# A change to a kernel

A Trainium2 kernel in raw Bass. Each change is traced through the code before it is run; then its result is given, and at the end why.

## The inputs

From the reference program:

~~~python
kernel_name = 'mk_xattn_seq_d4_seqx_r4_80d237'
~~~

The reference program's inputs, by name, type and shape:

~~~text
x: float32 [4, 512, 512]
ctx_2048: float32 [4, 512, 512]
mask_Bx1xSxS2_ff0: float32 [4, 1, 512, 512]
mask_1x1xSxS2_fc1: float32 [1, 1, 512, 512]
mask_Bx1xSxS2_ff1: float32 [4, 1, 512, 512]
L0_xattn_Wq: float32 [512, 512]
L0_xattn_bq: float32 [512]
L0_xattn_Wk: float32 [512, 128]
L0_xattn_bk: float32 [128]
L0_xattn_Wv: float32 [512, 128]
L0_xattn_bv: float32 [128]
L0_xattn_Wo: float32 [512, 512]
L0_xattn_bo: float32 [512]
L0_xattn_gamma: float32 [512]
L0_xattn_beta: float32 [512]
L1_xattn_ln1_s: float32 [512]
L1_xattn_ln1_b: float32 [512]
L1_xattn_w_qkv: float32 [512, 1536]
L1_xattn_b_qkv: float32 [1536]
L1_xattn_w_ao: float32 [512, 512]
L1_xattn_b_ao: float32 [512]
L1_xattn_ln2_s: float32 [512]
L1_xattn_ln2_b: float32 [512]
L1_xattn_w_q: float32 [512, 512]
L1_xattn_b_q: float32 [512]
L1_xattn_w_kv: float32 [512, 1024]
L1_xattn_b_kv: float32 [1024]
L1_xattn_w_co: float32 [512, 512]
L1_xattn_b_co: float32 [512]
L1_xattn_ln3_s: float32 [512]
L1_xattn_ln3_b: float32 [512]
L1_xattn_w1: float32 [512, 2048]
L1_xattn_b1: float32 [2048]
L1_xattn_w2: float32 [2048, 512]
L1_xattn_b2: float32 [512]
L2_xattn_ln1_w: float32 [512]
L2_xattn_ln1_b: float32 [512]
L2_xattn_ln2_w: float32 [512]
L2_xattn_ln2_b: float32 [512]
L2_xattn_maa_x: float32 [512]
L2_xattn_maa_w1: float32 [512, 160]
L2_xattn_maa_w2: float32 [5, 32, 512]
L2_xattn_maa_stack: float32 [1, 5, 512]
L2_xattn_time_decay: float32 [512]
L2_xattn_td_w1: float32 [512, 64]
L2_xattn_td_w2: float32 [64, 512]
L2_xattn_u: float32 [32, 16, 1]
L2_xattn_Wr: float32 [512, 512]
L2_xattn_Wk: float32 [512, 512]
L2_xattn_Wv: float32 [512, 512]
L2_xattn_Wg: float32 [512, 512]
L2_xattn_Wo: float32 [512, 512]
L2_xattn_gn_w: float32 [512]
L2_xattn_gn_b: float32 [512]
L2_xattn_ffn_maa_k: float32 [512]
L2_xattn_ffn_maa_r: float32 [512]
L2_xattn_Wfk: float32 [512, 512]
L2_xattn_Wfr: float32 [512, 512]
L2_xattn_Wfv: float32 [512, 512]
L3_xattn_ln1_w: float32 [512]
L3_xattn_ln1_b: float32 [512]
L3_xattn_ln2_w: float32 [512]
L3_xattn_ln2_b: float32 [512]
L3_xattn_maa_x: float32 [512]
L3_xattn_maa_w1: float32 [512, 160]
L3_xattn_maa_w2: float32 [5, 32, 512]
L3_xattn_maa_stack: float32 [5, 512]
L3_xattn_time_decay: float32 [512]
L3_xattn_decay_w1: float32 [512, 64]
L3_xattn_decay_w2: float32 [64, 512]
L3_xattn_faaaa: float32 [32, 16]
L3_xattn_Wr: float32 [512, 512]
L3_xattn_Wk: float32 [512, 512]
L3_xattn_Wv: float32 [512, 512]
L3_xattn_Wg: float32 [512, 512]
L3_xattn_Wo: float32 [512, 512]
L3_xattn_gn_w: float32 [512]
L3_xattn_gn_b: float32 [512]
L3_xattn_ffn_maa_k: float32 [512]
L3_xattn_ffn_maa_r: float32 [512]
L3_xattn_ffn_Wk: float32 [512, 512]
L3_xattn_ffn_Wr: float32 [512, 512]
L3_xattn_ffn_Wv: float32 [512, 512]
~~~

## The kernel

This version passes the check below. Parts that the changes do not touch are left out, as marked.

~~~python
from contextlib import ExitStack
import concourse.bass as bass
from concourse import mybir
F32 = mybir.dt.float32
F32R = mybir.dt.float32r
ALU = mybir.AluOpType
ACT = mybir.ActivationFunctionType
AX = mybir.AxisListType
P = 128
B, L, H = 4, 512, 512
C = H // P
FFN = 4
WSLOTS = 3
RING = 3
RING0 = 4
OBANK = 7
LAG = 2
PSLOTS = LAG + 1
# ... lines 19 to 22 left out
for _layer in (2, 3):
    VECTORS += [f'{n}_{_layer}' for n in RWKV_VECTORS]
# ... lines 25 to 31 stand in the diff
SMALL_MAA, SMALL_TD1, SMALL_TD2 = 0, C * 160, C * 224
HEADS = 8
# ... lines 34 to 37 left out
    def reach(self, *label):
        self.count += 1
        assert label not in self.marks, label
        self.marks[label] = self.count
        return self.sem, 1
    def when(self, *label):
        return self.sem, (self.known[label] if self.known is not None else 1)
class Ring:
    def __init__(self, known):
        self.labels, self.known = [], known
    def take(self, *label):
        self.labels.append(label)
        n = len(self.labels) - 1
        return RING0 + n % RING, self.labels[n - RING] if n >= RING else None
    def bank(self, *label):
        return RING0 + (self.known[label] if self.known is not None else 0) % RING
SIGNALS = ['tile_ready', 'scores_ready', 'context_ready', 'mlp_ready', 'vb_ready', 'reduced',
           'act_emptied', 'dve_emptied', 'exp_done', 'act_done', 'scores_taken', 'dve_done', 'inverse_done',
           'pool_done', 'normalised']
LOADS = ['x_in', 'xT_in', 'ctx_in', 'rows_in', 'mask0_in', 'mask1_in', 'mask2_in', 's0_in', 'stack0', 'stack1', 'out_done']
def build(nc, a, known, samples=B):
# ... lines 59 to 68 left out
    ctxT, at = place('ctxT', [P, C, L], at)
    wring, at = place('wring', [P, WSLOTS, C * H], at)
    maskA, at = place('maskA', [P, C, L], at)
    maskB, at = place('maskB', [P, C, L], at)
# ... lines 73 to 82 left out
    stats, at = place('stats', [P, C, 6], at)
    moments, at = place('moments', [P, C, 2], at)
    rstd, at = place('rstd', [P, C], at)
    varep, at = place('varep', [P, C], at)
    minus_half, at = place('minus_half', [P, 32], at)
    top_common = at
    rows, at = place('rows', [P, NROWS, H], at)
    srcT, at = place('srcT', [P, C, L], at)
    v1, at = place('v1', [P, C, H], at)
    v0, _ = place('v0', [P, C, 8, 32], at - 8192)
    oT, at = place('oT', [P, C, L], at)
    probs, at = place('probs', [P, PSLOTS, C, L], at)
    xn, _ = place('xn', [P, C, H], at - 4 * PSLOTS * C * L)
    pT, at = place('pT', [P, 4, C, L], at)
    hidden, _ = place('hidden', [P, 2, C, L], at - 4 * 4 * C * L)
    qstack, at = place('qstack', [96, 2, 4, L], at, F32R)
    kstack, at = place('kstack', [96, 2, 4, L], at, F32R)
# ... lines 100 to 109 left out
    xn2, _ = place('xn2', [P, C, H], at - 16 * C * L)
# ... lines 111 to 133 left out
    with ExitStack() as stack:
        ps = stack.enter_context(nc.psum_tensor('ps', [P, 8, 512], F32))
        sems = {n: stack.enter_context(nc.semaphore(n)) for n in SIGNALS + LOADS + [f'w{i}' for i in range(WSLOTS)]}
        setup_in = stack.enter_context(nc.semaphore('setup_in'))
        sig = {n: Signal(sems[n], (known or {}).get(n)) for n in SIGNALS}
        ring = Ring((known or {}).get('ring'))
        S = sig
        tile_ready, act_emptied, dve_emptied = S['tile_ready'], S['act_emptied'], S['dve_emptied']
        act_done, dve_done, pool_done = S['act_done'], S['dve_done'], S['pool_done']
# ... lines 143 to 162 left out
        def evac_wait(pe, label):
            if label in (act_emptied.known or {}):
                pe.wait_ge(*act_emptied.when(*label))
            else:
                pe.wait_ge(*dve_emptied.when(*label))
        def take(pe, *label):
            bank, before = ring.take(*label)
            if before is not None:
                evac_wait(pe, before)
            return ps[:, bank, :]
        uses = {b: n for n, b in enumerate(BLOCKS)}
        def weights(name):
            return wring[:, uses[name] % WSLOTS, :]
        def w_wait(pe, name):
            n = uses[name]
            pe.wait_ge(sems[f'w{n % WSLOTS}'], 16 * (n // WSLOTS + 1))
        loaded = [0]
        def load_weights(sp, upto, freed):
            while loaded[0] <= uses[upto]:
                n = loaded[0]
                if n >= WSLOTS:
# ... lines 184 to 190 stand in the diff
            LAST[f'up_{i}'] = ('up', i, 3)
        for l in (2, 3):
            LAST |= {f'small_{l}': ('decay', l, 3), f'maa2_{l}': ('mix', l, 'g', 3), f'k_{l}': ('kp', l, 3),
                     f'r_{l}': ('rp', l, 3), f'v_{l}': ('vp', l, 3), f'g_{l}': ('gp', l, 3), f'o_{l}': ('wo', l, 3),
                     f'fk_{l}': ('fk', l, 3), f'fr_{l}': ('fr', l, 3), f'fv_{l}': ('fv', l, 3)}
        def freed(name):
# ... lines 197 to 231 stand in the diff
                for t in range(C):
                    wait(pe, c, t)
                    m = nc.tensor.transpose(tile[:, t * P:(t + 1) * P], src[:, t, c * P:(c + 1) * P],
# ... lines 235 to 243 left out
                act.wait_ge(*tile_ready.when('lnT', tag, c))
# ... lines 245 to 264 left out
                return hi[:, idx, :], lo[:, idx, :]
        cross_src = ctxT
# ... lines 267 to 320 stand in the diff
                                pe.wait_ge(*S['normalised'].when(t, m, qc))
# ... lines 322 to 348 stand in the diff
            return stack_counts[(A.tag, g)]
        totals = [0, 0]
        for A in (A0, A1, A2):
# ... lines 352 to 354 left out
        def sp_stack(sp, A, g):
            t, s = A.tag, sems[f'stack{g % 2}']
            def copy(out, in_):
                return sp.dma_start(out.bitcast(F32), in_.bitcast(F32))
            if g >= 2:
                sp.wait_ge(*S['scores_ready'].when(t, 4 * (g - 2) + 3, C - 1))
            elif t > 0:
                sp.wait_ge(*S['scores_ready'].when(t - 1, (31 if t == 1 else 15), C - 1))
            if A.shared:
                if g == 0:
                    for j in range(4):
                        sp.wait_ge(*pool_done.when('qlo', t, j))
                    sp.wait_ge(*pool_done.when('klo', t, 0))
            else:
                sp.wait_ge(*pool_done.when('qlo', t, g))
                sp.wait_ge(*pool_done.when('klo', t, g))
            for part, (q, k) in enumerate(((hi, hi), (lo, hi), (hi, lo))):
                r = part * A.hd
                if A.shared:
                    copy(qstack[r:r + 16, g % 2, :, :], q[16 * g:16 * g + 16, 0:4, :]).then_inc(s, 16)
                    copy(kstack[r:r + 16, g % 2, 0, :], (khi0 if k is hi else klo0)[16 * g:16 * g + 16, :]).then_inc(s, 16)
                else:
                    for i in range(4):
                        copy(qstack[r:r + 32, g % 2, i, :], q[32 * i:32 * i + 32, A.qi(g), :]).then_inc(s, 16)
                        copy(kstack[r:r + 32, g % 2, i, :], k[32 * i:32 * i + 32, A.ki(g), :]).then_inc(s, 16)
        def act_split(act, A, kind, g):
            t = A.tag
            label = ('k', t) if kind == 'k' and A.shared else (kind, t, g)
            act.wait_ge(*tile_ready.when(*label))
            prev = last_split.get(kind)
            if prev is not None:
                act.wait_ge(*pool_done.when(*prev))
            last_split[kind] = (f'{kind}lo', t, g)
            s = 0 if kind == 'q' else 1
            bias = scaled[:, t * C + g:t * C + g + 1] if kind == 'q' else col(A.bk, g)
            nc.scalar.activation(split[:, s, :], ps[:, ring.bank(*label), :], ACT.Identity, bias=bias,
                                 scale=A.scale if kind == 'q' else 1.0).then_inc(*act_emptied.reach(*label))
            if not A.shared and g >= 2:
                act.wait_ge(sems[f'stack{g % 2}'], stack_total(A, g - 2))
            act.wait_ge(*act_emptied.when(*label))
            nc.scalar.activation(A.parts(kind, g)[0], split[:, s, :], ACT.Copy).then_inc(*act_done.reach(f'{kind}hi', t, g))
        last_split = {}
        def pool_split(pool, A, kind, g):
            t, s = A.tag, 0 if kind == 'q' else 1
            high, low = A.parts(kind, g)
            pool.wait_ge(*act_done.when(f'{kind}hi', t, g))
            nc.gpsimd.tensor_tensor(low, split[:, s, :], high.bitcast(F32), ALU.subtract)\
                .then_inc(*pool_done.reach(f'{kind}lo', t, g))
        def act_attention(act, A):
            t = A.tag
# ... lines 405 to 425 stand in the diff
                act.wait_ge(*S['scores_taken'].when(t, n, qc) if A.shared else dve_done.when('sm', t, n, qc))
# ... lines 427 to 456 stand in the diff
                    if tc == 0:
                        dve.wait_ge(*pool_done.when('v0', 'clear'))
                    for par in range(2):
                        o = v0[:, tc, :, :].rearrange('p (g two) d -> p two g d', two=2)[:, par, :, 16 * par:16 * par + 16]
                        i0 = tile[:, 0:128].rearrange('p (g two d) -> p two g d', two=2, d=16)[:, par, :, :]
                        i1 = rows[:, A.rowbv, 0:128].rearrange('p (g two d) -> p two g d', two=2, d=16)[:, par, :, :]
                        ins = nc.vector.tensor_tensor(o, i0, i1, ALU.add)
                    ins.then_inc(*dve_emptied.reach('v', t, tc))
# ... lines 465 to 470 stand in the diff
            def inverse(n):
                for qc in range(C):
                    dve.wait_ge(*S['exp_done'].when(t, n, qc))
# ... lines 474 to 477 left out
                    dve.wait_ge(*tile_ready.when('pT', t, n - PSLOTS, C - 1))
            def add_max(n, qc):
                s = n % PSLOTS
                if A.shared:
                    dve.wait_ge(*S['scores_ready'].when(t, n, qc))
                    src, other, fin = ps[:, qc, :], A.mask[:, qc, :], S['scores_taken'].reach(t, n, qc)
                else:
                    dve.wait_ge(*S['scores_taken'].when(t, n, qc))
                    src, other, fin = probs[:, s, qc, :], neg[:, qc, :], dve_done.reach('sm', t, n, qc)
# ... lines 487 to 493 left out
            for n in range(A.heads + LAG):
# ... lines 495 to 497 left out
                if A.shared:
                    for qc in range(C):
                        if n < A.heads:
                            add_max(n, qc)
                        if qc == 1 and 0 < n <= A.heads:
                            inverse(n - 1)
# ... lines 504 to 510 stand in the diff
                    for step in ('m0', 'm1', 'a0', 'i', 'm2', 'a1', 'm3', 'a2', 'a3'):
                        if step == 'i' and 0 < n <= A.heads:
                            inverse(n - 1)
                        if step[0] == 'm' and n < A.heads:
# ... lines 515 to 525 stand in the diff
                nc.gpsimd.tensor_tensor(x[:, tc, :], x[:, tc, :], rows[:, row, :], ALU.add)\
                    .then_inc(*pool_done.reach('biased', t, tc))
        def pool_attention(pool, A):
# ... lines 529 to 545 stand in the diff
                    nc.gpsimd.tensor_scalar(p, p, row_inv[:, (n - 1) % PSLOTS, qc:qc + 1], 1.0, ALU.mult, ALU.mult)\
                        .then_inc(*S['normalised'].reach(t, n - 1, qc))
        def pool_neg(pool, A):
# ... lines 549 to 551 left out
            ins = None
            for qc in range(C):
                ins = nc.gpsimd.tensor_scalar(neg[:, qc, :], A.mask[:, qc, :], -1.0, 10000.0, ALU.add, ALU.mult)
# ... lines 555 to 558 left out
        def pe_rwkv(pe, l):
# ... lines 560 to 574 left out
            for name in MIXES:
                f = MIX_ROW[name]
                r, part = (32 * f, 0) if f < 4 else (0, 1)
# ... lines 578 to 658 left out
                to_N(pe, take(pe, 'wo', l, tc), weights(f'o_{l}'), gated, tc, fin=tile_ready.reach('wo', l, tc))
# ... lines 660 to 670 left out
            w_wait(pe, f'fv_{l}')
            for c in range(C):
                pe.wait_ge(*act_done.when('kk', l, c))
# ... lines 674 to 680 stand in the diff
                    if c == 0:
                        dve.wait_ge(*pool_done.when('prev', tag))
                    nc.vector.tensor_tensor(sx[:, c, :], xa[:, c, 0:L], xa[:, c, 1:L + 1], ALU.subtract)\
# ... lines 684 to 750 left out
            def heads(ap):
# ... lines 752 to 770 left out
            for c in range(C):
                dve.wait_ge(*act_emptied.when('gnT', l, c))
# ... lines 773 to 793 stand in the diff
                act.wait_ge(*tile_ready.when('z', l, part))
                nc.scalar.activation(z[0:rows_, part, :], ps[0:rows_, ring.bank('z', l, part), :], ACT.Tanh)\
                    .then_inc(*act_emptied.reach('z', l, part))
# ... lines 797 to 845 left out
            for c in range(C):
# ... lines 847 to 850 left out
                nc.scalar.activation(mix[:, 3, c, :], mix[:, 3, c, :], ACT.Square).then_inc(*act_done.reach('kk', l, c))
            for tc in range(C):
                act.wait_ge(*tile_ready.when('fr', l, tc))
# ... lines 854 to 864 stand in the diff
                    m = mix[:, MIX_AT[name], c, :]
                    nc.gpsimd.tensor_tensor(m, m, xa[:, c, 1:L + 1], ALU.add).then_inc(*pool_done.reach('mix', l, name, c))
# ... lines 867 to 874 left out
            for tc in range(C):
                pool.wait_ge(*dve_done.when('gsq', l, tc))
                nc.gpsimd.tensor_scalar(gsq[:, tc, :], gsq[:, tc, :], 1.0 / HS, 1e-5, ALU.mult, ALU.add)\
                    .then_inc(*pool_done.reach('gvar', l, tc))
# ... lines 879 to 886 stand in the diff
                def _(pool):
                    for s in sems.values():
                        nc.gpsimd.sem_clear(s)
            with nc.Block() as block:
                @block.tensor
                def _(pe):
# ... lines 893 to 907 stand in the diff
                            pe.wait_ge(*act_emptied.when('up', i, c))
                        for tc in range(C):
                            for fc in range(C):
# ... lines 911 to 916 stand in the diff
                        up(i)
                        down(i - 1)
                    down(FFN - 1)
                    for l in (2, 3):
                        pe_rwkv(pe, l)
                @block.scalar
                def _(act):
# ... lines 924 to 929 stand in the diff
                    for i in range(FFN):
                        for c in range(C):
                            act.wait_ge(*tile_ready.when('up', i, c))
                            if i >= 2:
                                act.wait_ge(*S['mlp_ready'].when(f'down_{i - 2}'))
                            nc.scalar.activation(hidden[:, i % 2, c, :], ps[:, ring.bank('up', i, c), :],
                                                 ACT.Gelu_apprx_tanh, bias=col(f'b1_{i}', c))\
                                .then_inc(*act_emptied.reach('up', i, c))
                    for l in (2, 3):
                        act_rwkv(act, l)
# ... lines 940 to 988 stand in the diff
                    pool_norm(pool, 'ln3', 1e-5)
                    pool.wait_ge(sems['rows_in'], 48)
# ... lines 991 to 993 left out
                @block.sync
# ... lines 995 to 1026 stand in the diff
                    for l in (2, 3):
                        load_weights(sp, f'fv_{l}', freed)
                    fin = dve_done.when('x', 3, C - 1)
# ... lines 1030 to 1041 left out
def _arrays(v):
# ... lines 1043 to 1055 left out
    k2, w2 = np.split(g('w_kv'), 2, 1)
# ... lines 1057 to 1112 left out
~~~

## The check

Each version is built for the chip and then run in the instruction-level simulator with its race detector on. The run must end, and the outputs must be finite and agree with the reference within bounds. A version can fail by a data race, a semaphore race, a deadlock, NaN or inf, wrong values, a read of memory that it has not written, or a refusal by the build. The simulator fills memory that was never written with NaN and refuses most reads of bytes that still belong to an earlier tile.

## Change 1, to the kernel above

~~~diff
--- before.py
+++ after.py
@@ -25,7 +25,7 @@
 COL = {n: C * k for k, n in enumerate(VECTORS)}
 ROWS = {0: ['bv', 'bo', 'gamma', 'beta'], 1: ['bv', 'b_ao', 'bv2', 'b_co', 'b2']}
 NROWS = 4
-BLOCKS = ['kv0', 'q0', 'o0', 'v1', 'q1', 'k1', 'o1', 'v2', 'q2', 'k2', 'o2',
+BLOCKS = ['kv0', 'q0', 'o0', 'q1', 'k1', 'v1', 'o1', 'k2', 'v2', 'q2', 'o2',
           'up_0', 'up_1', 'down_0', 'up_2', 'down_1', 'up_3', 'down_2', 'down_3']
 for _layer in (2, 3):
     BLOCKS += [f'{n}_{_layer}' for n in ('small', 'maa2', 'k', 'r', 'v', 'g', 'o', 'fk', 'fr', 'fv')]
@@ -184,7 +184,7 @@
                     sp.wait_ge(*freed(BLOCKS[n - WSLOTS]))
                 sp.dma_start(wring[:, n % WSLOTS, :], a['blocks'][n]).then_inc(sems[f'w{n % WSLOTS}'], 16)
                 loaded[0] += 1
-        LAST = {'kv0': ('k', 0), 'q0': ('q', 0, 3), 'o0': ('out', 0, 3),
+        LAST = {'kv0': ('v', 0, 3), 'q0': ('q', 0, 3), 'o0': ('out', 0, 3),
                 'v1': ('v', 1, 3), 'q1': ('q', 1, 3), 'k1': ('k', 1, 3), 'o1': ('out', 1, 3),
                 'v2': ('v', 2, 3), 'q2': ('q', 2, 3), 'k2': ('k', 2, 3), 'o2': ('out', 2, 3)}
         for i in range(FFN):
@@ -197,35 +197,46 @@
             if name.startswith('down'):
                 return S['mlp_ready'].when(name)
             return tile_ready.when(*LAST[name])
-        def to_T(pe, tile, w, src, oc, rows_=P, width=H, base_=0, fin=None):
+        def to_T(pe, tile, w, src, oc, base_=0, fin=None, fcs=range(C), ready=None):
+            for fc in fcs:
+                if ready is not None:
+                    ready(fc)
+                m = nc.tensor.matmul(tile, w[:, base_ + fc * H + oc * P:base_ + fc * H + (oc + 1) * P],
+                                     src[:, fc, :], start=(fc == 0), stop=(fc == C - 1))
+            if C - 1 in fcs:
+                m.then_inc(*fin)
+        def to_N(pe, tile, w, src, tc, n=H, base_=0, fin=None, ready=None):
             for fc in range(C):
-                m = nc.tensor.matmul(tile[0:rows_, :], w[:, base_ + fc * width + oc * P:base_ + fc * width + oc * P + rows_],
-                                     src[:, fc, :], start=(fc == 0), stop=(fc == C - 1))
-            m.then_inc(*fin)
-        def to_N(pe, tile, w, src, tc, n=H, base_=0, fin=None):
-            for fc in range(C):
+                if ready is not None:
+                    ready(fc)
                 m = nc.tensor.matmul(tile[:, 0:n], src[:, fc, tc * P:(tc + 1) * P],
                                      w[:, fc * H + base_:fc * H + base_ + n], start=(fc == 0), stop=(fc == C - 1))
             m.then_inc(*fin)
-        def dve_norm(dve, tag, ready, out, version):
-            for tc in range(C):
-                if ready is not None:
-                    ready(dve, tc)
-                nc.vector.bn_stats(stats[:, tc, :], x[:, tc, :]).then_inc(*dve_done.reach('stats', tag, tc))
-            for tc in range(C):
-                dve.wait_ge(*dve_done.when('stats', tag, tc))
-                nc.vector.bn_aggr(moments[:, tc, :], stats[:, tc, :]).then_inc(*dve_done.reach('moments', tag, tc))
-            dve.wait_ge(*pool_done.when('rstd', tag))
-            for tc in range(C):
-                nc.vector.tensor_scalar(out[:, tc, :], x[:, tc, :], moments[:, tc, 0:1], rstd[:, tc:tc + 1],
-                                        ALU.subtract, ALU.mult).then_inc(*dve_done.reach('xn', tag, tc))
+        def dve_stats(dve, tag, tc):
+            nc.vector.bn_stats(stats[:, tc, :], x[:, tc, :]).then_inc(*dve_done.reach('stats', tag, tc))
+            dve.wait_ge(*dve_done.when('stats', tag, tc))
+            nc.vector.bn_aggr(moments[:, tc, :], stats[:, tc, :]).then_inc(*dve_done.reach('moments', tag, tc))
+        def dve_normalise(dve, tag, tc, out):
+            dve.wait_ge(*pool_done.when('rstd', tag, tc))
+            nc.vector.tensor_scalar(out[:, tc, :], x[:, tc, :], moments[:, tc, 0:1], rstd[:, tc:tc + 1],
+                                    ALU.subtract, ALU.mult).then_inc(*dve_done.reach('xn', tag, tc))
+        def dve_norm(dve, tag, out, before, after=None):
+            for tc in range(C + 1):
+                if tc < C:
+                    before(tc)
+                    dve_stats(dve, tag, tc)
+                if tc > 0:
+                    dve_normalise(dve, tag, tc - 1, out)
+                    if after is not None:
+                        after(tc - 1)
         def pool_norm(pool, tag, eps):
-            pool.wait_ge(*dve_done.when('moments', tag, C - 1))
-            nc.gpsimd.tensor_scalar(varep[:, :], moments[:, :, 1], 1.0, eps, ALU.mult, ALU.add)\
-                .then_inc(*pool_done.reach('varep', tag))
-            pool.wait_ge(*pool_done.when('varep', tag))
-            nc.gpsimd.tensor_tensor(rstd[:, :], varep[:, :], minus_half[:, 0:C], ALU.pow)\
-                .then_inc(*pool_done.reach('rstd', tag))
+            for tc in range(C):
+                pool.wait_ge(*dve_done.when('moments', tag, tc))
+                nc.gpsimd.tensor_scalar(varep[:, tc:tc + 1], moments[:, tc, 1:2], 1.0, eps, ALU.mult, ALU.add)\
+                    .then_inc(*pool_done.reach('varep', tag, tc))
+                pool.wait_ge(*pool_done.when('varep', tag, tc))
+                nc.gpsimd.tensor_tensor(rstd[:, tc:tc + 1], varep[:, tc:tc + 1], minus_half[:, 0:1], ALU.pow)\
+                    .then_inc(*pool_done.reach('rstd', tag, tc))
         def pe_turn(pe, tag, src, what, wait, matrix=None):
             for c in range(C):
                 tile = take(pe, what, tag, c)
@@ -267,54 +278,74 @@
         A0 = Attention(0, 16, 8, 128, 'kv0', 128, 'q0', 'kv0', 0, cross_src, 'o0', 0, 'bk0', 0.25, maskA, 0, 1)
         A1 = Attention(1, 32, 4, 512, 'v1', 0, 'q1', 'k1', 0, srcT, 'o1', 1, 'bk1', 32.0 ** -0.5, maskB, 0, 1)
         A2 = Attention(2, 32, 4, 512, 'v2', 0, 'q2', 'k2', 0, cross_src, 'o2', 2, 'bk2', 32.0 ** -0.5, maskA, 2, 3)
-        def pe_q(pe, A, g):
-            to_T(pe, take(pe, 'q', A.tag, g), weights(A.qblk), srcT, g, fin=tile_ready.reach('q', A.tag, g))
-        def pe_k(pe, A, g):
+        def pe_q(pe, A, g, fcs=range(C), tile=None, ready=None):
+            tile = take(pe, 'q', A.tag, g) if tile is None else tile
+            to_T(pe, tile, weights(A.qblk), srcT, g, fcs=fcs, ready=ready, fin=tile_ready.reach('q', A.tag, g) if C - 1 in fcs else None)
+            return tile
+        def pe_k(pe, A, g, fcs=range(C), tile=None, ready=None):
             label = ('k', A.tag) if A.shared else ('k', A.tag, g)
-            to_T(pe, take(pe, *label), weights(A.kblk), A.src, 0 if A.shared else g, base_=A.koff,
-                 fin=tile_ready.reach(*label))
+            tile = take(pe, *label) if tile is None else tile
+            to_T(pe, tile, weights(A.kblk), A.src, 0 if A.shared else g, base_=A.koff, fcs=fcs, ready=ready,
+                 fin=tile_ready.reach(*label) if C - 1 in fcs else None)
+            return tile
+        def pe_values(pe, A):
+            w_wait(pe, A.vblk)
+            for tc in range(C):
+                to_N(pe, take(pe, 'v', A.tag, tc), weights(A.vblk), A.src, tc, n=A.vcols, base_=A.voff,
+                     fin=tile_ready.reach('v', A.tag, tc))
+        def pe_queries(pe, A):
+            w_wait(pe, A.qblk)
+            if A.tag == 0:
+                pe.wait_ge(sems['xT_in'], 16)
+            for g in range(4 if A.shared else 2):
+                pe_q(pe, A, g, ready=(lambda fc: pe.wait_ge(*act_emptied.when('lnT', f'ln{A.tag}', fc))) if A.tag > 0 and g == 0 else None)
         def pe_attention(pe, A):
             t = A.tag
-            w_wait(pe, A.vblk)
-            if A.src is ctxT and t == 0:
+            if t == 0:
+                w_wait(pe, A.kblk)
                 pe.wait_ge(sems['ctx_in'], 16)
+                pe_k(pe, A, 0)
+                pe_queries(pe, A)
+                pe_values(pe, A)
             if t == 1:
-                pe.wait_ge(*act_emptied.when('lnT', 'ln1', C - 1))
-            for tc in range(C):
-                to_N(pe, take(pe, 'v', t, tc), weights(A.vblk), A.src, tc, n=A.vcols, base_=A.voff,
-                     fin=tile_ready.reach('v', t, tc))
-            if A.shared:
-                pe_k(pe, A, 0)
-            w_wait(pe, A.qblk)
-            if t == 0:
-                pe.wait_ge(sems['xT_in'], 16)
-            if t == 2:
-                pe.wait_ge(*act_emptied.when('lnT', 'ln2', C - 1))
-            for g in range(4 if A.shared else 1):
-                pe_q(pe, A, g)
-            if not A.shared:
+                pe_queries(pe, A)
                 w_wait(pe, A.kblk)
                 pe_k(pe, A, 0)
-            for n in range(A.heads + LAG):
+                pe_k(pe, A, 1)
+                pe_values(pe, A)
+            if t == 2:
+                pe_queries(pe, A)
+            part = None
+            for n in range(A.heads + LAG + 1):
                 g, i = divmod(n, 4)
-                if n < A.heads:
-                    if i == 0:
-                        pe.wait_ge(sems[f'stack{g % 2}'], stack_total(A, g))
-                    for qc in range(C):
+                m = n - LAG
+                mg, mi = divmod(m, 4)
+                vg = mg - 1
+                first, final = (vg % 2 == 0, vg % 2 == 1) if A.shared else (True, True)
+                if n < A.heads and i == 0:
+                    pe.wait_ge(sems[f'stack{g % 2}'], stack_total(A, g))
+                for kc in range(C):
+                    if n < A.heads:
                         if n >= 1:
-                            pe.wait_ge(*S['scores_taken'].when(t, n - 1, qc))
-                        m = nc.tensor.matmul(ps[:, qc, :], qstack[0:A.kt, g % 2, i, qc * P:(qc + 1) * P],
-                                             kstack[0:A.kt, g % 2, 0 if A.shared else i, :], start=True, stop=True)
-                        m.then_inc(*S['scores_ready'].reach(t, n, qc))
-                    if not A.shared and g + 1 < A.groups:
-                        if i == 0:
-                            pe_q(pe, A, g + 1)
-                        if i == 1:
-                            pe_k(pe, A, g + 1)
-                m = n - LAG
-                if m >= 0:
-                    mg, mi = divmod(m, 4)
-                    for kc in range(C):
+                            pe.wait_ge(*S['scores_taken'].when(t, n - 1, kc))
+                        nc.tensor.matmul(ps[:, kc, :], qstack[0:A.kt, g % 2, i, kc * P:(kc + 1) * P],
+                                         kstack[0:A.kt, g % 2, 0 if A.shared else i, :], start=True, stop=True)\
+                            .then_inc(*S['scores_ready'].reach(t, n, kc))
+                    if m >= 0 and mi == 0 and vg >= 0:
+                        if kc == 0:
+                            if first and vg > 0:
+                                pe.wait_ge(*act_done.when('context', t, (vg // 2 if A.shared else vg) - 1))
+                            if vg == 0:
+                                for tc in range(C):
+                                    pe.wait_ge(*dve_emptied.when('v', t, tc))
+                        for h in range(4):
+                            evac_wait(pe, ('pT', t, 4 * vg + h, kc))
+                        for h in range(4):
+                            lhs = v0[:, kc, vg, :] if A.shared else v1[:, kc, (4 * vg + h) * 32:(4 * vg + h + 1) * 32]
+                            ins = nc.tensor.matmul(ps[32 * h:32 * h + 32, OBANK, :], lhs, pT[:, h, kc, :],
+                                                   start=(kc == 0 and first), stop=(kc == C - 1 and final))
+                        ins.then_inc(*S['context_ready'].reach(t, vg, kc))
+                    if 0 <= m < A.heads:
                         tile = take(pe, 'pT', t, m, kc)
                         for qc in range(C):
                             if kc == 0:
@@ -322,27 +353,12 @@
                             ins = nc.tensor.transpose(tile[:, qc * P:(qc + 1) * P],
                                                       probs[:, m % PSLOTS, qc, kc * P:(kc + 1) * P], ident[:, :])
                         ins.then_inc(*tile_ready.reach('pT', t, m, kc))
-                    if mi == 3:
-                        first, final = (mg % 2 == 0, mg % 2 == 1) if A.shared else (True, True)
-                        if first and mg > 0:
-                            pe.wait_ge(*act_done.when('context', t, (mg // 2 if A.shared else mg) - 1))
-                        if mg == 0:
-                            for tc in range(C):
-                                pe.wait_ge(*dve_emptied.when('v', t, tc))
-                        for h in range(4):
-                            for kc in range(C):
-                                evac_wait(pe, ('pT', t, 4 * mg + h, kc))
-                        for kc in range(C):
-                            for h in range(4):
-                                lhs = v0[:, kc, mg, :] if A.shared else v1[:, kc, (4 * mg + h) * 32:(4 * mg + h + 1) * 32]
-                                ins = nc.tensor.matmul(ps[32 * h:32 * h + 32, OBANK, :], lhs, pT[:, h, kc, :],
-                                                       start=(kc == 0 and first), stop=(kc == C - 1 and final))
-                        ins.then_inc(*S['context_ready'].reach(t, mg))
+                    if not A.shared and g + 2 < A.groups and kc < 2 and i < 2:
+                        part = (pe_q, pe_k)[i](pe, A, g + 2, fcs=(2 * kc, 2 * kc + 1), tile=None if kc == 0 else part)
             w_wait(pe, A.oblk)
-            for c in range(C):
-                pe.wait_ge(*act_done.when('context', t, c))
-            for tc in range(C):
-                to_N(pe, take(pe, 'out', t, tc), weights(A.oblk), oT, tc, fin=tile_ready.reach('out', t, tc))
+            for tc in range(C):
+                to_N(pe, take(pe, 'out', t, tc), weights(A.oblk), oT, tc, fin=tile_ready.reach('out', t, tc),
+                     ready=(lambda fc: pe.wait_ge(*act_done.when('context', t, fc))) if tc == 0 else None)
         nstack = {0: 6, 1: 24}
         stack_counts = {}
         def stack_total(A, g):
@@ -405,21 +421,19 @@
             if t == 1:
                 act.wait_ge(sems['stack0'], stack_total(A0, 6))
                 act.wait_ge(sems['stack1'], stack_total(A0, 7))
-            if t == 2:
-                act.wait_ge(sems['stack0'], stack_total(A1, 2))
-                act.wait_ge(sems['stack1'], stack_total(A1, 3))
             if A.shared:
                 act_split(act, A, 'k', 0)
-            for g in range(4 if A.shared else 1):
+            for g in range(4 if A.shared else 2):
                 act_split(act, A, 'q', g)
-            if not A.shared:
+            if t == 1:
                 act_split(act, A, 'k', 0)
+                act_split(act, A, 'k', 1)
             def empty(m, kc):
                 if A.owner[kc] != 'a':
                     return
                 act.wait_ge(*tile_ready.when('pT', t, m, kc))
                 if m >= 4:
-                    act.wait_ge(*S['context_ready'].when(t, m // 4 - 1))
+                    act.wait_ge(*S['context_ready'].when(t, m // 4 - 1, kc))
                 nc.scalar.activation(pT[:, m % 4, kc, :], ps[:, ring.bank('pT', t, m, kc), :], ACT.Copy)\
                     .then_inc(*act_emptied.reach('pT', t, m, kc))
             def exp(n, qc):
@@ -427,30 +441,29 @@
                 p = probs[:, n % PSLOTS, qc, :]
                 nc.scalar.activation(p, p, ACT.Exp, bias=row_max[:, n % PSLOTS, qc:qc + 1], scale=-1.0,
                                      accum_out=row_sum[:, n % PSLOTS, qc:qc + 1]).then_inc(*S['exp_done'].reach(t, n, qc))
-            for n in range(A.heads + LAG):
+            for n in range(A.heads + LAG + 1):
                 g, i = divmod(n, 4)
                 m = n - LAG
-                if n < A.heads and not A.shared and g + 1 < A.groups:
-                    if i == 0:
-                        act_split(act, A, 'q', g + 1)
-                    if i == 1:
-                        act_split(act, A, 'k', g + 1)
-                for step in ('e0', 'e1', 'x0', 'e2', 'x1', 'e3', 'x2', 'x3'):
-                    if step[0] == 'e' and m >= 0:
+                if m >= 5 and (m - 1) % 4 == 0 and (not A.shared or (m // 4) % 2 == 0):
+                    vg = m // 4 - 1
+                    c = vg // 2 if A.shared else vg
+                    act.wait_ge(*S['context_ready'].when(t, vg, C - 1))
+                    nc.scalar.activation(oT[:, c, :], ps[:, OBANK, :], ACT.Copy).then_inc(*act_done.reach('context', t, c))
+                for step in ('e0', 'e1', 'x0', 's', 'e2', 'x1', 'e3', 'x2', 'x3'):
+                    if step == 's' and not A.shared and g + 2 < A.groups and i < 2:
+                        act_split(act, A, 'qk'[i], g + 2)
+                    if step[0] == 'e' and 0 <= m < A.heads:
                         empty(m, int(step[1]))
                     if step[0] == 'x' and n < A.heads:
                         exp(n, int(step[1]))
-                if m >= 0 and m % 4 == 3 and (not A.shared or (m // 4) % 2 == 1):
-                    c = m // 8 if A.shared else m // 4
-                    act.wait_ge(*S['context_ready'].when(t, m // 4))
-                    nc.scalar.activation(oT[:, c, :], ps[:, OBANK, :], ACT.Copy).then_inc(*act_done.reach('context', t, c))
-        def dve_attention(dve, A):
+            c = C - 1
+            act.wait_ge(*S['context_ready'].when(t, A.groups - 1, C - 1))
+            nc.scalar.activation(oT[:, c, :], ps[:, OBANK, :], ACT.Copy).then_inc(*act_done.reach('context', t, c))
+        def dve_values(dve, A, tiles):
             t = A.tag
-            if t == 0:
-                dve.wait_ge(sems['rows_in'], 16)
-            if t == 1:
-                dve.wait_ge(sems['rows_in'], 32)
-            for tc in range(C):
+            if t < 2:
+                dve.wait_ge(sems['rows_in'], 16 * (t + 1))
+            for tc in tiles:
                 dve.wait_ge(*tile_ready.when('v', t, tc))
                 tile = ps[:, ring.bank('v', t, tc), :]
                 if A.shared:
@@ -465,6 +478,10 @@
                 else:
                     nc.vector.tensor_tensor(v1[:, tc, :], tile, rows[:, A.rowbv, :], ALU.add)\
                         .then_inc(*dve_emptied.reach('v', t, tc))
+        def dve_attention(dve, A):
+            t = A.tag
+            if t < 2:
+                dve_values(dve, A, range(C))
             dve.wait_ge(sems['mask%d_in' % t], 16)
             if t > 0:
                 dve.wait_ge(*pool_done.when('neg', t))
@@ -504,7 +521,7 @@
                         if m >= 0 and A.owner[qc] == 'd':
                             dve.wait_ge(*tile_ready.when('pT', t, m, qc))
                             if m >= 4:
-                                dve.wait_ge(*S['context_ready'].when(t, m // 4 - 1))
+                                dve.wait_ge(*S['context_ready'].when(t, m // 4 - 1, qc))
                             nc.vector.tensor_copy(pT[:, m % 4, qc, :], ps[:, ring.bank('pT', t, m, qc), :])\
                                 .then_inc(*dve_emptied.reach('pT', t, m, qc))
                 else:
@@ -515,11 +532,12 @@
                             times_mask(n, int(step[1]))
                         if step[0] == 'a' and n < A.heads:
                             add_max(n, int(step[1]))
-            dve.wait_ge(*pool_done.when('biased', t, C - 1))
-            for tc in range(C):
-                dve.wait_ge(*tile_ready.when('out', t, tc))
-                nc.vector.tensor_tensor(x[:, tc, :], ps[:, ring.bank('out', t, tc), :], x[:, tc, :], ALU.add)\
-                    .then_inc(*dve_emptied.reach('out', t, tc))
+        def residual(dve, t, tc):
+            dve.wait_ge(*pool_done.when('biased', t, tc))
+            dve.wait_ge(*tile_ready.when('out', t, tc))
+            nc.vector.tensor_tensor(x[:, tc, :], ps[:, ring.bank('out', t, tc), :], x[:, tc, :], ALU.add)\
+                .then_inc(*dve_emptied.reach('out', t, tc))
+            dve.wait_ge(*dve_emptied.when('out', t, tc))
         def pool_bias(pool, t, row, before):
             for tc in range(C):
                 before(pool, tc)
@@ -529,17 +547,18 @@
             t = A.tag
             if A.shared:
                 pool_split(pool, A, 'k', 0)
-            for g in range(4 if A.shared else 1):
+            for g in range(4 if A.shared else 2):
                 pool_split(pool, A, 'q', g)
-            if not A.shared:
+            if t == 1:
                 pool_split(pool, A, 'k', 0)
+                pool_split(pool, A, 'k', 1)
             for n in range(1, A.heads + 1):
                 g, i = divmod(n - 1, 4)
-                if not A.shared and g + 1 < A.groups:
-                    if i == 0:
-                        pool_split(pool, A, 'q', g + 1)
+                if not A.shared and g + 2 < A.groups:
                     if i == 1:
-                        pool_split(pool, A, 'k', g + 1)
+                        pool_split(pool, A, 'q', g + 2)
+                    if i == 2:
+                        pool_split(pool, A, 'k', g + 2)
                 pool.wait_ge(*S['inverse_done'].when(t, n - 1))
                 for qc in range(C):
                     p = probs[:, (n - 1) % PSLOTS, qc, :]
@@ -674,7 +693,6 @@
             for tc in range(C):
                 to_N(pe, take(pe, 'fv', l, tc), weights(f'fv_{l}'), mix[:, 3], tc, fin=tile_ready.reach('fv', l, tc))
         def dve_rwkv(dve, l):
-            dve_norm(dve, f'a{l}', None, xn2, l)
             def shift_mix(tag, mixes):
                 for c in range(C):
                     dve.wait_ge(*act_emptied.when('lnT', tag, c))
@@ -773,21 +791,27 @@
                 dve.wait_ge(*act_emptied.when('gp', l, c))
                 nc.vector.tensor_tensor(gated[:, c, :], squared[:, c, :], gT[:, c, :], ALU.mult)\
                     .then_inc(*dve_done.reach('gated', l, c))
-            for tc in range(C):
+            def add_wo(tc):
                 dve.wait_ge(*tile_ready.when('wo', l, tc))
                 nc.vector.tensor_tensor(x[:, tc, :], ps[:, ring.bank('wo', l, tc), :], x[:, tc, :], ALU.add)\
                     .then_inc(*dve_emptied.reach('wo', l, tc))
-            dve_norm(dve, f'f{l}', lambda e, tc: e.wait_ge(*dve_emptied.when('wo', l, tc)), xn2, l)
+                dve.wait_ge(*dve_emptied.when('wo', l, tc))
+            dve_norm(dve, f'f{l}', xn2, add_wo)
             shift_mix(f'f{l}', ((1, 'ffn_k', 'xk2'), (2, 'ffn_r', 'xr2')))
-            for tc in range(C):
+            def add_ffn(tc):
                 dve.wait_ge(*act_emptied.when('fr', l, tc))
                 dve.wait_ge(*tile_ready.when('fv', l, tc))
                 nc.vector.tensor_tensor(recT[:, tc, :], ps[:, ring.bank('fv', l, tc), :], gT[:, tc, :], ALU.mult)\
                     .then_inc(*dve_emptied.reach('fv', l, tc))
-            for tc in range(C):
                 dve.wait_ge(*dve_emptied.when('fv', l, tc))
                 nc.vector.tensor_tensor(x[:, tc, :], x[:, tc, :], recT[:, tc, :], ALU.add)\
                     .then_inc(*dve_done.reach('x', l, tc))
+                dve.wait_ge(*dve_done.when('x', l, tc))
+            if l == 2:
+                dve_norm(dve, 'a3', xn2, add_ffn)
+            else:
+                for tc in range(C):
+                    add_ffn(tc)
         def act_rwkv(act, l):
             act_norm(act, f'a{l}', xa, f'ln1_w_{l}', f'ln1_b_{l}', shift=1)
             for part, rows_ in enumerate((128, 32)):
@@ -854,11 +878,10 @@
                 nc.scalar.activation(gT[:, tc, :], ps[:, ring.bank('fr', l, tc), :], ACT.Sigmoid)\
                     .then_inc(*act_emptied.reach('fr', l, tc))
         def pool_rwkv(pool, l):
-            def previous(tag, token, before):
-                before(pool)
+            def previous(tag, token):
                 nc.gpsimd.tensor_copy(xa[:, :, 0:1], ctxT[:, :, token:token + 1]).then_inc(*pool_done.reach('prev', tag))
-            previous(f'a{l}', 1, lambda e: e.wait_ge(*dve_done.when('moments', f'a{l}', C - 1)))
             pool_norm(pool, f'a{l}', 1e-5)
+            previous(f'a{l}', 1)
             for name in MIXES:
                 for c in range(C):
                     pool.wait_ge(*dve_emptied.when('mix', l, name, c))
@@ -879,8 +902,8 @@
                 pool.wait_ge(*pool_done.when('gvar', l, tc))
                 nc.gpsimd.tensor_tensor(ginv[:, tc, :], gsq[:, tc, :], minus_half[:, 0:32], ALU.pow)\
                     .then_inc(*pool_done.reach('ginv', l, tc))
-            previous(f'f{l}', 0, lambda e: e.wait_ge(*dve_done.when('moments', f'f{l}', C - 1)))
             pool_norm(pool, f'f{l}', 1e-5)
+            previous(f'f{l}', 0)
         with nc.Fori(0, samples) as b:
             with nc.Block() as block:
                 @block.gpsimd
@@ -893,15 +916,18 @@
                     pe_attention(pe, A0)
                     pe_norm_turn(pe, 'ln1', xn)
                     pe_attention(pe, A1)
+                    w_wait(pe, A2.kblk)
+                    pe_k(pe, A2, 0)
+                    pe_k(pe, A2, 1)
+                    pe_values(pe, A2)
                     pe_norm_turn(pe, 'ln2', xn)
                     pe_attention(pe, A2)
                     pe_norm_turn(pe, 'ln3', xn)
-                    for c in range(C):
-                        pe.wait_ge(*act_emptied.when('lnT', 'ln3', c))
                     def up(i):
                         w_wait(pe, f'up_{i}')
                         for c in range(C):
-                            to_T(pe, take(pe, 'up', i, c), weights(f'up_{i}'), srcT, c, fin=tile_ready.reach('up', i, c))
+                            to_T(pe, take(pe, 'up', i, c), weights(f'up_{i}'), srcT, c, fin=tile_ready.reach('up', i, c),
+                                 ready=(lambda fc: pe.wait_ge(*act_emptied.when('lnT', 'ln3', fc))) if (i, c) == (0, 0) else None)
                     def down(i):
                         w_wait(pe, f'down_{i}')
                         for c in range(C):
@@ -911,6 +937,8 @@
                                 m = nc.tensor.matmul(ps[:, tc, :], hidden[:, i % 2, fc, tc * P:(tc + 1) * P],
                                                      weights(f'down_{i}')[:, fc * H:(fc + 1) * H],
                                                      start=(i == 0 and fc == 0), stop=(i == FFN - 1 and fc == C - 1))
+                            if i == FFN - 1 and tc < C - 1:
+                                m.then_inc(*S['mlp_ready'].reach('tile', tc))
                         m.then_inc(*S['mlp_ready'].reach(f'down_{i}'))
                     up(0)
                     for i in range(1, FFN):
@@ -924,6 +952,10 @@
                     act_attention(act, A0)
                     act_norm(act, 'ln1', srcT, 'ln1_s', 'ln1_b')
                     act_attention(act, A1)
+                    act.wait_ge(sems['stack0'], stack_total(A1, 2))
+                    act.wait_ge(sems['stack1'], stack_total(A1, 3))
+                    act_split(act, A2, 'k', 0)
+                    act_split(act, A2, 'k', 1)
                     act_norm(act, 'ln2', srcT, 'ln2_s', 'ln2_b')
                     act_attention(act, A2)
                     act_norm(act, 'ln3', srcT, 'ln3_s', 'ln3_b')
@@ -940,49 +972,52 @@
                 @block.vector
                 def _(dve):
                     dve_attention(dve, A0)
-                    dve_norm(dve, 'ln0', lambda e, tc: e.wait_ge(*dve_emptied.when('out', 0, tc)), xn, 0)
-                    for tc in range(C):
+                    def affine(tc):
                         dve.wait_ge(*dve_done.when('xn', 'ln0', tc))
                         nc.vector.tensor_tensor(xn[:, tc, :], xn[:, tc, :], rows[:, 2, :], ALU.mult)\
                             .then_inc(*dve_done.reach('gamma', tc))
-                    for tc in range(C):
                         dve.wait_ge(*dve_done.when('gamma', tc))
                         nc.vector.tensor_tensor(x[:, tc, :], xn[:, tc, :], rows[:, 3, :], ALU.add)\
                             .then_inc(*dve_done.reach('x', 0, tc))
-                    dve_norm(dve, 'ln1', lambda e, tc: e.wait_ge(*dve_done.when('x', 0, tc)), xn, 1)
+                        dve.wait_ge(*dve_done.when('x', 0, tc))
+                        dve_stats(dve, 'ln1', tc)
+                    dve_norm(dve, 'ln0', xn, lambda tc: residual(dve, 0, tc), affine)
+                    for tc in range(C):
+                        dve_normalise(dve, 'ln1', tc, xn)
                     dve_attention(dve, A1)
-                    dve_norm(dve, 'ln2', lambda e, tc: e.wait_ge(*dve_emptied.when('out', 1, tc)), xn, 2)
+                    dve_norm(dve, 'ln2', xn, lambda tc: residual(dve, 1, tc))
+                    dve_values(dve, A2, range(C))
                     dve_attention(dve, A2)
-                    dve_norm(dve, 'ln3', lambda e, tc: e.wait_ge(*dve_emptied.when('out', 2, tc)), xn, 3)
-                    dve.wait_ge(*S['mlp_ready'].when(f'down_{FFN - 1}'))
-                    dve.wait_ge(*pool_done.when('biased', 'mlp', C - 1))
-                    for tc in range(C):
+                    dve_norm(dve, 'ln3', xn, lambda tc: residual(dve, 2, tc))
+                    def add_mlp(tc):
+                        dve.wait_ge(*(S['mlp_ready'].when('tile', tc) if tc < C - 1 else S['mlp_ready'].when(f'down_{FFN - 1}')))
+                        dve.wait_ge(*pool_done.when('biased', 'mlp', tc))
                         nc.vector.tensor_tensor(x[:, tc, :], ps[:, tc, :], x[:, tc, :], ALU.add)\
                             .then_inc(*dve_done.reach('x', 1, tc))
-                    for tc in range(C):
                         dve.wait_ge(*dve_done.when('x', 1, tc))
+                    dve_norm(dve, 'a2', xn2, add_mlp)
                     nc.vector.tensor_copy(pick[:, :].rearrange('p (j h i) -> p j h i', j=HS, h=HEADS),
                                           ident[:, :].rearrange('p (h j) -> p j h', h=HEADS).unsqueeze(3)
                                           .to_broadcast([P, HS, HEADS, HS])).then_inc(*dve_done.reach('pick'))
                     dve.wait_ge(*dve_done.when('pick'))
                     dve_rwkv(dve, 2)
-                    for tc in range(C):
-                        dve.wait_ge(*dve_done.when('x', 2, tc))
                     dve_rwkv(dve, 3)
                 @block.gpsimd
                 def _(pool):
                     nc.gpsimd.memset(v0[:, :, :, :], 0.0).then_inc(*pool_done.reach('v0', 'clear'))
+                    pool_attention(pool, A0)
                     pool.wait_ge(sems['x_in'], 16)
                     pool.wait_ge(sems['rows_in'], 16)
                     pool_bias(pool, 0, A0.rowbo, lambda e, tc: None)
-                    pool_attention(pool, A0)
                     pool_norm(pool, 'ln0', 1e-6)
+                    pool_norm(pool, 'ln1', 1e-5)
                     pool_neg(pool, A1)
-                    pool_norm(pool, 'ln1', 1e-5)
                     pool.wait_ge(sems['rows_in'], 32)
                     pool_bias(pool, 1, A1.rowbo, lambda e, tc: e.wait_ge(*dve_done.when('xn', 'ln1', tc)))
                     pool_attention(pool, A1)
                     pool_norm(pool, 'ln2', 1e-5)
+                    pool_split(pool, A2, 'k', 0)
+                    pool_split(pool, A2, 'k', 1)
                     pool_neg(pool, A2)
                     pool_bias(pool, 2, A2.rowbo, lambda e, tc: e.wait_ge(*dve_done.when('xn', 'ln2', tc)))
                     pool_attention(pool, A2)
@@ -995,32 +1030,36 @@
                 def _(sp):
                     def load(dst, src, name):
                         sp.dma_start(dst, src).then_inc(sems[name], 16)
+                    load_weights(sp, 'kv0', freed)
                     load(ctxT[:, :, :], a['ctxT'][b].rearrange('(c p) t -> p c t', p=P), 'ctx_in')
-                    load_weights(sp, 'kv0', freed)
                     load(srcT[:, :, :], a['xT'][b].rearrange('(c p) t -> p c t', p=P), 'xT_in')
                     load_weights(sp, 'q0', freed)
                     load(rows[:, 0:4, :], a['rows0'].unsqueeze(0).to_broadcast([P, 4, H]), 'rows_in')
                     load(maskA[:, :, :], a['mask0'][b].rearrange('(c p) t -> p c t', p=P), 'mask0_in')
-                    load(x[:, :, :], a['x'][b].rearrange('(c p) t -> p c t', p=P), 'x_in')
-                    load(maskB[:, :, :], a['mask1'].rearrange('(c p) t -> p c t', p=P), 'mask1_in')
-                    load_weights(sp, 'o0', freed)
                     for g in range(A0.groups):
                         sp_stack(sp, A0, g)
-                        if g == 0:
-                            load_weights(sp, 'q1', freed)
+                        if g == 1:
+                            load(x[:, :, :], a['x'][b].rearrange('(c p) t -> p c t', p=P), 'x_in')
+                            load(maskB[:, :, :], a['mask1'].rearrange('(c p) t -> p c t', p=P), 'mask1_in')
+                            load_weights(sp, 'k1', freed)
                     sp.wait_ge(*dve_done.when('x', 0, C - 1))
                     load(rows[:, :, :], a['rows1'][0:NROWS].unsqueeze(0).to_broadcast([P, NROWS, H]), 'rows_in')
                     load(maskA[:, :, :], a['mask2'][b].rearrange('(c p) t -> p c t', p=P), 'mask2_in')
-                    load_weights(sp, 'k1', freed)
-                    for A in (A1, A2):
-                        if A is A2:
-                            load(rows[:, 0, :], a['rows1'][NROWS:].to_broadcast([P, H]), 'rows_in')
-                        for g in range(A.groups):
-                            sp_stack(sp, A, g)
-                            if g == 0:
-                                load_weights(sp, f'o{A.tag}', freed)
-                        if A.tag == 1:
-                            load_weights(sp, 'k2', freed)
+                    load_weights(sp, 'v1', freed)
+                    sp_stack(sp, A1, 0)
+                    sp_stack(sp, A1, 1)
+                    load_weights(sp, 'o1', freed)
+                    sp_stack(sp, A1, 2)
+                    sp_stack(sp, A1, 3)
+                    load_weights(sp, 'k2', freed)
+                    load_weights(sp, 'v2', freed)
+                    load(rows[:, 0, :], a['rows1'][NROWS:].to_broadcast([P, H]), 'rows_in')
+                    load_weights(sp, 'q2', freed)
+                    sp_stack(sp, A2, 0)
+                    sp_stack(sp, A2, 1)
+                    load_weights(sp, 'o2', freed)
+                    sp_stack(sp, A2, 2)
+                    sp_stack(sp, A2, 3)
                     load_weights(sp, 'down_3', freed)
                     sp.wait_ge(*dve_done.when('x', 1, C - 1))
                     load(s0[:, :, :], a['ctx'][b, 2:2 + HS, :].rearrange('(c r) (q j) -> (r q) c j', c=C, j=HS), 's0_in')
~~~

### Trace

Step 1. Hunks in order.
- BLOCKS: order kv0, q0, o0, q1, k1, v1, o1, k2, v2, q2, o2; `wring` slots are n % 3. LAST['kv0'] becomes ('v',0,3).
- `to_T` loses `rows_` and `width`, gains `fcs` and `ready`; `to_N` gains `ready`.
- Norms go per tile: `stats`, `moments`, `varep`, `rstd` columns.
- `pe_attention`: two q/k groups up front, later q/k in halves, score/context/transpose interleaved by kc, context one head later; `context_ready` gains kc.
- `act_attention`, `dve_values`, `residual`, pool splits follow that.
- rwkv: `add_wo`, `add_ffn` merged with norms; `previous` after `pool_norm`.
- Blocks: A2 k and v before ln2's transposes; MLP tile signals on `mlp_ready`; `a2` norm merged with the MLP add into `xn2`; SP loads reordered.

Step 2. Weight slots. Indices: q1=3, k1=4, v1=5, o1=6, k2=7, v2=8, q2=9, o2=10, up_0=11. Load 3 waits ('v',0,3), which follows k(0) and all v(0) on PE, so slot 0 is free. Load 4 waits ('q',0,3). Load 5 waits ('out',0,3). Load 6 waits ('q',1,3); 7 waits ('k',1,3); 8 waits ('v',1,3); 9 waits ('out',1,3); 10 waits ('k',2,3). Each is the block's last reader. The `w_wait` for v1 asks 16*(5//3+1)=32 on w2, two loads.

Step 3. Can SP block PE? `load_weights(sp, 'o1')` stands before `sp_stack(sp, A1, 2)`. q(1,3) is issued at n=4, which needs only stack1 from group 1, already issued. For A2, `o2` waits k(2,3), issued at n=5, again needing group 1 only. Group 2 is first needed at n=8. In A0, SP waits v(0,3) after stacks 0 and 1; PE issues all v(0) before scores. No cycle.

Step 4. PSUM ring during the halved q/k. At n=4 of A1 the takes run pT(2,0), q3, pT(2,1), pT(2,2), pT(2,3). q3's second half comes after pT(2,1), which has another bank. pT(2,3) is three takes after q3 and waits its evacuation. ScalarE runs `'s'` after e0, e1, x0; e1 needs pT(2,1) and s needs the q half issued directly after it. x0 needs score (4,0), issued at kc=0. DVE's part for x0 needs no later PE work. The order closes. `fcs=(0,1)` then `(2,3)` gives start at fc=0, stop and increment at fc=3.

Step 5. Transposes now precede scores kc=1..3. Does normalised(m) depend on a score of n=m+2? `inverse(n - 1)` runs in DVE trip n, so inverse(m) falls in trip m+1, a trip earlier. Pool's q split sits at index 4g+1 and needs ScalarE's trip 4g; PE needs normalised(4g+1) at n=4g+3. The k split is likewise a trip behind. No loop.

Step 6. Context. For A0, m=4 gives vg=0: kc=0 reads pT[0..3,0] after `evac_wait`, then transposes head 4. Evacuation of pT(4,kc) into slot 0 waits `context_ready.when(t, 0, kc)`. Middle, m=12: vg=2, first, waits act_done context 0; ScalarE copied it at m=9 (m//4=2, vg=1, c=0). Last, m=32 at n=34: vg=7, loop length heads+LAG+1 reaches it; the closing copy waits (7,3) and writes c=3. A1: m=5, 9, 13 copy c=0, 1, 2, and the last is outside. The four matmuls of a kc write separate 32-partition quadrants, so a `start` clears only its own quadrant, as the Trainium skill's PSUM page describes. ScalarE's read of bank 7 ends before the next group's first write.

Step 7. Operand split buffers. `act_split` g=2 and 3 wait the stack DMAs of g-2. A1 waits A0's stacks 6 and 7. A2's early k splits wait `stack_total(A1, 2)` and `(A1, 3)`, moved ahead of them. `last_split` still orders `split` reuse after pool's low part. Stack increments of A2 follow pool's lows, hence ScalarE's waits; no foreign increment can satisfy them.

Step 8. A2 early. Takes: k0, k1, v0..v3, lnT. v3 waits DVE's evacuation of v0; DVE reaches `dve_values` after ln2, which needs only out(1) and pool's rstd. Pool does ln2 before its k splits. ScalarE's second k split waits pool's first. No cycle. `v1` is rewritten after residual has seen out(1), hence after all A1 context matmuls. `dve_values` for t=2 has no rows wait; A2.rowbv is 2, loaded with the batch DVE waited for at 32. The later DMA touches row 0; its last attention reader, `dve_values(A1)`, precedes scores_taken(1,6,·), which precedes scores_ready(1,7,3) that SP waited for. `srcT` is rewritten only after lnT tiles, in PE order after A1's matmuls.

Step 9. Norms. `dve_stats('ln1', tc)` overwrites moments[tc] while pool may still read it for ln0? DVE waited rstd('ln0',tc) and the `xn` completion before. Pool's ln1 write of rstd[tc] waits moments('ln1',tc), after ln0's read. In pool, varep to rstd carries its own wait. Bn_stats to bn_aggr is waited too, as DVE read-after-write requires. x[tc] is waited in residual, affine, add_mlp, add_wo and add_ffn.

Step 10. MLP end. Tiles 0..2 increment `mlp_ready` at the last fc, and tile 3 increments down_3. DVE reads bank tc while PE writes banks tc+1 onward: different banks. `normalise(0)` writes `xn2` while PE still reads hidden[:,1]. Does `xn2` alias it? Its offset is `at - 16*C*L`, 32768 bytes back, the size of a four-slot `mix`; the preceding placements are left out. In the attention region rows are at 0..8192 and hidden[:,1] at 65536..73728 from `top_common`. No printed line shows an overlap, so this stays open.

Step 11. `a3` merged with add_ffn writes `xn2` while PE reads `mix[:, 3]` for fv. If `xn2` is mix slot 0, 8192 bytes, slot 3 is apart. Earlier fk and fr readers precede fv(0) in PE order, and MATMULs complete in program order. Columns 0 of `xa` are still written after all of a tag's moments, since `pool_norm` waits each.

Step 12. Other names. `x_in` is loaded after stack 1 and waited before `pool_bias(0)`; DVE waits biased(0,tc). maskB is awaited by mask1_in. Removed `rows_`/`width` parameters could matter to a left-out call in `pe_rwkv`; no printed call uses them.

Step 13. Weighing: no fault follows from the printed lines. The riskiest new access is the early `xn2` write beside the last down matmuls, whose placement is only partly visible. The riskiest visible one is pT reuse against the delayed context, closed by `act.wait_ge(*S['context_ready'].when(t, m // 4 - 1, kc))` and its DVE twin. A pass is forecast, with a race through the `xn2` alias as the main alternative.

Verdict before the run: it passes the check (chance of passing: 77 in 100).

### Result

The version passed the check.

## Why change 1 passed

A near version failed with a data race:

~~~text
RaceCondition: Single-core race (core 0)
WRITE(wring_51) without proper synchronization with prior op READ(wring_51) which is PE instruction #33, but this WRITE is only synchronized with PE instructions through #20. The current op is SDMA packets on HWDGE queue of SP (qSPDynamicHW) engines 0,1,2,3,4,5,6,7,8,9,10,11,12,13,14,15 (#27 on engine 0).
Prior Instruction I-264 :  PE Matmult wait:S[dve_emptied]>=1 out=[dt.float32@ps_set+3072:[[4096, 128], [1, 128]]] in=[dt.float32@wring_51_set+128:[[6144, 128], [1, 128]], dt.float32@ctxT_50_set+384:[[2048, 128], [1, 128]]] start_tensor_calc=True stop_tensor_calc=False tile_size=(128, 128) tile_position=(0, 0) 
[cut]
~~~

From that version to this one (the hunks that bear on the fault; 4 others are left out):

~~~diff
--- before.py
+++ after.py
@@ -185,5 +185,5 @@
                 sp.dma_start(wring[:, n % WSLOTS, :], a['blocks'][n]).then_inc(sems[f'w{n % WSLOTS}'], 16)
                 loaded[0] += 1
-        LAST = {'kv0': ('k', 0), 'q0': ('q', 0, 3), 'o0': ('out', 0, 3),
+        LAST = {'kv0': ('v', 0, 3), 'q0': ('q', 0, 3), 'o0': ('out', 0, 3),
                 'v1': ('v', 1, 3), 'q1': ('q', 1, 3), 'k1': ('k', 1, 3), 'o1': ('out', 1, 3),
                 'v2': ('v', 2, 3), 'q2': ('q', 2, 3), 'k2': ('k', 2, 3), 'o2': ('out', 2, 3)}
~~~

The easiest place to break is reuse of `wring` slot 0. PE now issues k(0), the four q(0), then v(0), and k and v both read block `kv0`. Load 3 (`q1`) goes to slot 3 % 3 = 0, so by the code's `freed` rule it must wait for the last reader, v(0,3). The line `LAST = {'kv0': ('v', 0, 3), ...` names that reader.

The near version kept `('k', 0)`. Its message shows an SP DMA writing the weight ring with no synchronization that covers the read by PE #33. The printed operands fit v(0), tc=3, fc=0: weight offset 128 is `voff` in slot 0, `ctxT` offset 384 is 3*128, and output 3072 is bank 6. The ring takes k, q0..q3, v0..v3 put v3 in bank 6, behind the evacuation of v0, hence `dve_emptied>=1`. Counting matmuls gives 4 + 16 + 12 + 1 = 33.

"Through #20" is the last q(0) matmul. That order likely reaches SP through the `pool_done` waits of `sp_stack`, since k(0) ends at #4. It covers no v(0) matmul. PE completes matmuls in program order (Trainium skill, TensorE page), so waiting for v(0,3) covers every `kv0` read.

The trace in hindsight. The forecast was right. Step 2 decided it: load 3 waits for `('v',0,3)`, the condition whose absence raced in the near run.

Step 8 is false in "which needs only out(1) and pool's rstd": `residual` also has `dve.wait_ge(*pool_done.when('biased', t, tc))`. Pool issues that bias before `pool_attention(pool, A1)`, so no cycle follows.

Step 4 is too strong in "DVE's part for x0 needs no later PE work". DVE runs `'m0', 'm1', 'a0'` in that order, so x0 also stands behind score (4,1), which PE issues at kc=1. PE issues that score before pT(2,1) and before the second q half, so the order still closes.

Step 10 left the `xn2` placement open, and step 11 argued from an assumed slot ("If `xn2` is mix slot 0"). Step 12 left open a possible `rows_`/`width` call. All three touch left-out lines. The pass settles them for the build and simulator only; a chip run is not run.

To carry over. When two matmul groups that share one weight block change order on PE, check that the wait freeing the block's slot names the group now issued last.
